# Graph network with max-pool SAGE, propagation, graph attention and mixture-of-experts layers

A Trainium2 kernel in raw Bass, and a series of changes to it. Each change is traced through the code, then its result is given.

The kernel counts edges into 625 by 625 matrices with one-hot matmuls, then runs two max-pooling SAGE layers, a propagation step, three attention layers and three mixture-of-experts layers. Each stage is a block with a separate program per engine: the tensor engine fills PSUM banks, the vector and scalar engines read them into SBUF, and gpsimd builds diagonals for row broadcasts. Explicit semaphores order the engines, usually raised by the last matmul of a group or by the instruction that empties a bank, and `Chain` gives the vector engine waits on its own results. SAGE keeps four rows in flight through a ring of PSUM regions and `masked` slots, and the expert stage alternates pairs of banks. Expert weights for the next layer are loaded over the current ones once the matmuls that read them have signalled.

## The inputs

The reference program's inputs, by name, type and shape:

~~~text
x: float32 [625, 128]
src: int32 [20625]
dst: int32 [20625]
L0_gnn_Wp1: float32 [128, 128]
L0_gnn_bp1: float32 [128]
L0_gnn_Ws1: float32 [128, 128]
L0_gnn_Wn1: float32 [128, 128]
L0_gnn_b1: float32 [128]
L0_gnn_Wp2: float32 [128, 128]
L0_gnn_bp2: float32 [128]
L0_gnn_Ws2: float32 [128, 128]
L0_gnn_Wn2: float32 [128, 128]
L0_gnn_b2: float32 [128]
L2_gnn_W0: float32 [128, 256]
L2_gnn_a_src0: float32 [4, 64]
L2_gnn_a_dst0: float32 [4, 64]
L2_gnn_b0: float32 [256]
L2_gnn_W1: float32 [256, 256]
L2_gnn_a_src1: float32 [4, 64]
L2_gnn_a_dst1: float32 [4, 64]
L2_gnn_b1: float32 [256]
L2_gnn_W2: float32 [256, 128]
L2_gnn_a_src2: float32 [1, 128]
L2_gnn_a_dst2: float32 [1, 128]
L2_gnn_b2: float32 [128]
L3_gnn_W_in: float32 [128, 256]
L3_gnn_b_in: float32 [256]
L3_gnn_router_W: float32 [3, 512, 8]
L3_gnn_router_b: float32 [3, 8]
L3_gnn_weak_W: float32 [3, 4, 256, 256]
L3_gnn_weak_b: float32 [3, 4, 256]
L3_gnn_strong_W1: float32 [3, 4, 256, 512]
L3_gnn_strong_b1: float32 [3, 4, 512]
L3_gnn_strong_W2: float32 [3, 4, 512, 256]
L3_gnn_strong_b2: float32 [3, 4, 256]
L3_gnn_conf_W: float32 [3, 256, 1]
L3_gnn_conf_b: float32 [3, 1]
L3_gnn_W_out: float32 [256, 128]
L3_gnn_b_out: float32 [128]
~~~

## The kernel

This version passes the check below. Parts that the changes do not touch are left out, as marked.

~~~python
from contextlib import ExitStack
import concourse.bass as bass
from concourse import mybir
N = 625
P = 125
T = N // P
E = 20625
CHUNKS = E // P
D = 128
FULL = 128
WIDE = 4 * P
EDGE = 512 - WIDE
HEADS = 4
HID = 256
LAYERS = 3
NEXP = 8
NW = 4
NS = 4
FF = 512
NEG_SLOPE = 0.2
BIG = 1.0e30
EPS = 1e-5
ALU = mybir.AluOpType
ACT = mybir.ActivationFunctionType
AX = mybir.AxisListType
# ... lines 26 to 30 left out
ROWS = ((0, WIDE), (WIDE, N))
class Chain:
    def __init__(self, eng, sem):
        self.eng, self.sem, self.done, self.loop = eng, sem, 0, 0
    def link(self, ins):
        self.done += 1
        ins.then_inc(self.sem, 1)
        self.eng.wait_ge(self.sem, self.loop + self.done)
    def enter(self, i, per_turn):
        self.start, self.per_turn = self.done, per_turn
        self.loop = i * per_turn
    def leave(self, turns):
        assert self.done - self.start == self.per_turn, self.done - self.start
        self.loop = 0
        self.done = self.start + turns * self.per_turn
def build(nc, a, out, stage=99):
    with ExitStack() as ctx:
        def sb(name, shape, dt=F32):
            return ctx.enter_context(nc.sbuf_tensor(name, shape, dt))
        def sem(name):
            return ctx.enter_context(nc.semaphore(name))
        psum = ctx.enter_context(nc.psum_tensor("psum", [FULL, 8 * 512], F32))
        def wide(b):
            return psum[:, b * 512 + EDGE:b * 512 + EDGE + N]
        def bank(b):
            return psum[:, b * 512:(b + 1) * 512]
# ... lines 57 to 62 left out
        count_loop = sb("count_loop", [P, T, N])
        no_edge_t = sb("no_edge_t", [P, T, N], BF16)
        recip_deg = sb("recip_deg", [P, T])
        xa = sb("xa", [P, T, D])
# ... lines 67 to 83 left out
        b_in = sb("b_in", [1, HID])
        w_router = sb("w_router", [FULL, LAYERS, 4, NEXP + 1])
        b_router = sb("b_router", [1, LAYERS, NEXP + 1])
        w_weak = sb("w_weak", [FULL, 2, NW, HID])
        b_weak = sb("b_weak", [P, LAYERS, NW * HID])
        w_strong1 = sb("w_strong1", [FULL, NS, 2, FF])
        b_strong1 = sb("b_strong1", [FULL, LAYERS, NS, 4])
        w_strong2 = sb("w_strong2", [FULL, NS, 4, HID])
        b_strong2 = sb("b_strong2", [NEXP, LAYERS, HID])
        w_out = sb("w_out", [FULL, 2, D])
        b_out = sb("b_out", [1, D])
        edges_loaded = sem("edges_loaded")
        x_loaded = sem("x_loaded")
        sage_loaded = sem("sage_loaded")
        gat_loaded = sem("gat_loaded")
        moe_loaded = sem("moe_loaded")
        weak_loaded = sem("weak_loaded")
        strong_loaded = [sem(f"strong{e}_loaded") for e in range(NS)]
        consts_ready = sem("consts_ready")
        dve_chain = sem("dve_chain")
        ln_var_ready = sem("ln_var_ready")
        ln_std_ready = sem("ln_std_ready")
        n_sage, n_gat, n_moe = [0], [0], [0]
        def layernorm_vector(chain, r, y, k):
            for t in range(T):
                last = nc.vector.bn_stats(ln_stats[:, t, :], r[:, t, :])
            chain.link(last)
            for t in range(T):
                last = nc.vector.bn_aggr(ln_mv[:, t, :], ln_stats[:, t, :])
# ... lines 113 to 120 left out
        def layernorm_scalar(k):
            nc.scalar.wait_ge(ln_var_ready, k)
            nc.scalar.activation(ln_std[:, :], ln_var[:, :], ACT.Sqrt).then_inc(ln_std_ready, 1)
        def dump(src):
            dumped = sem("dumped")
            with nc.Block() as block:
                @block.sync
                def _(sp):
                    sp.dma_start(out.rearrange("(t p) f -> p t f", p=P), src).then_inc(dumped, 16)
                    sp.wait_ge(dumped, 16)
        adjacency(nc, locals())
        if stage == 0:
# ... lines 133 to 146 left out
    def __init__(self, d):
        self.__dict__.update(d)
def adjacency(nc, names):
    g = Names(names)
    a = g.a
    TURN = 5
    TURNS = CHUNKS // TURN
    assert TURNS * TURN == CHUNKS
    with ExitStack() as ctx:
        def sb(name, shape, dt=F32):
            return ctx.enter_context(nc.sbuf_tensor(name, shape, dt))
        def sem(name):
            return ctx.enter_context(nc.semaphore(name))
# ... lines 160 to 165 left out
        onehot_ready = sem("onehot_ready")
        onehot_used = sem("onehot_used")
        counts_ready = sem("counts_ready")
        counts_copied_v = sem("counts_copied_v")
        counts_copied_s = sem("counts_copied_s")
        turned = sem("turned")
        turned_copied_v = sem("turned_copied_v")
        turned_copied_s = sem("turned_copied_s")
        ident_zero = sem("ident_zero")
        count_w = sem("count_w")
        pool_chain = sem("pool_chain")
        psum = g.psum
        def row_main(t):
            return psum[0:P, t * 512 + EDGE:(t + 1) * 512]
        def row_rest(t):
            b, k = (5, t) if t < 4 else (6, 0)
            return psum[0:P, b * 512 + EDGE + P * k:b * 512 + EDGE + P * (k + 1)]
        with nc.Block() as block:
            @block.sync
            def _(sp):
                for i, name in enumerate(("src", "dst")):
                    sp.dma_start(ends_i[:, i, :], a[name].rearrange("(p c) -> p c", c=CHUNKS)).then_inc(g.edges_loaded, 16)
                sp.dma_start(g.xa[:, :, :], a["x"].rearrange("(t p) f -> p t f", p=P)).then_inc(g.x_loaded, 16)
                for i, name in enumerate(("Wp1", "Ws1", "Wn1", "Wp2", "Ws2", "Wn2")):
                    sp.dma_start(g.w_sage[:, i, :], a["L0_gnn_" + name]).then_inc(g.sage_loaded, 16)
                for i, name in enumerate(("bp1", "b1", "bp2")):
                    sp.dma_start(g.b_sage[:, i:i + 1], a["L0_gnn_" + name].rearrange("(p o) -> p o", o=1)).then_inc(g.sage_loaded, 16)
                sp.dma_start(g.b_sage2[:, :], a["L0_gnn_b2"].rearrange("(o f) -> o f", o=1)).then_inc(g.sage_loaded, 16)
                for i, w in enumerate((g.w_gat0, g.w_gat1, g.w_gat2)):
                    sp.dma_start(w[:, :, :], a[f"L2_gnn_W{i}"].rearrange("(k p) f -> p k f", p=FULL)).then_inc(g.gat_loaded, 16)
                    for j, side in enumerate(("src", "dst")):
                        vec = a[f"L2_gnn_a_{side}{i}"].rearrange("h c -> (h c)")
                        sp.dma_start(g.att[i][:, j, :], vec.partition_broadcast(P)).then_inc(g.gat_loaded, 16)
                    sp.dma_start(g.b_gat[i][:, :], a[f"L2_gnn_b{i}"].partition_broadcast(P)).then_inc(g.gat_loaded, 16)
            @block.gpsimd
            def _(pool):
# ... lines 202 to 212 left out
                with nc.allow_non_contiguous_dma(reason="small weights, once"):
                    for l in range(LAYERS):
                        pool.dma_start(g.w_router[:, l, :, 0:NEXP], a["L3_gnn_router_W"][l].rearrange("(k p) e -> p k e", p=FULL)).then_inc(g.moe_loaded, 16)
                        pool.dma_start(g.w_router[:, l, 0:2, NEXP:NEXP + 1], a["L3_gnn_conf_W"][l].rearrange("(k p) e -> p k e", p=FULL)).then_inc(g.moe_loaded, 16)
                        pool.dma_start(g.b_strong1[:, l, :, :], a["L3_gnn_strong_b1"][l].rearrange("e (k p) -> p e k", p=FULL)).then_inc(g.moe_loaded, 16)
                    pool.dma_start(g.b_router[:, :, 0:NEXP], a["L3_gnn_router_b"].rearrange("(o l) e -> o l e", o=1)).then_inc(g.moe_loaded, 16)
                    pool.dma_start(g.b_router[:, :, NEXP:NEXP + 1], a["L3_gnn_conf_b"].rearrange("(o l) e -> o l e", o=1)).then_inc(g.moe_loaded, 16)
                    pool.dma_start(g.b_strong2[NW:NEXP, :, :], a["L3_gnn_strong_b2"].rearrange("l e f -> e l f")).then_inc(g.moe_loaded, 16)
                    pool.dma_start(g.b_weak[:, :, :], a["L3_gnn_weak_b"].rearrange("l e f -> l (e f)").partition_broadcast(P)).then_inc(g.moe_loaded, 16)
                    pool.dma_start(g.w_in[:, :], a["L3_gnn_W_in"]).then_inc(g.moe_loaded, 16)
# ... lines 223 to 234 left out
            def _(act):
                act.wait_ge(counts_ready, 1)
                for t in range(3):
                    nc.scalar.copy(g.count[:, t, 0:WIDE], row_main(t)).then_inc(counts_copied_s, 1)
                act.wait_ge(turned, 1)
                for t in range(3):
                    nc.scalar.copy(g.count_t[:, t, 0:WIDE], row_main(t)).then_inc(turned_copied_s, 1)
            @block.tensor
            def _(pe):
                def chunk(k, ready, start, stop):
                    pe.wait_ge(onehot_ready, ready)
                    for s in range(T):
                        lhs = onehot[:, k, 0, s * P:(s + 1) * P]
                        nc.tensor.matmul(row_main(s), lhs, onehot[:, k, 1, 0:WIDE], start=start, stop=stop,
                                         skip_group_check=True)
                        last = nc.tensor.matmul(row_rest(s), lhs, onehot[:, k, 1, WIDE:N],
                                                start=start and s in (0, 4), stop=stop, skip_group_check=True)
                    return last
# ... lines 253 to 269 left out
            def _(dve):
# ... lines 271 to 275 left out
                def chunk(k, c):
                    for side in range(2):
                        last = nc.vector.tensor_scalar(onehot[:, k, side, :], node[:, :], ends[:, side, ds(c, 1)],
                                                       None, ALU.is_equal)
                    last.then_inc(onehot_ready, 1)
# ... lines 281 to 288 left out
                def copy_rows(to, copied):
                    for t in (3, 4):
                        nc.vector.tensor_copy(to[:, t, 0:WIDE], row_main(t)).then_inc(copied, 1)
                    nc.vector.tensor_copy(to[:, 0:4, WIDE:N], rests).then_inc(copied, 1)
                    nc.vector.tensor_copy(to[:, 4, WIDE:N], row_rest(4)).then_inc(copied, 1)
# ... lines 294 to 298 left out
                nc.vector.tensor_scalar(g.has_edge_t[:, :, :], g.count_t[:, :, :], 1.0, None, ALU.min)
                nc.vector.tensor_scalar(g.no_edge_t[:, :, :], g.count_t[:, :, :], 0.0, -BIG, ALU.is_le, ALU.mult)
                chain.link(nc.vector.tensor_reduce(g.recip_deg[:, :], g.count_t[:, :, :], AX.X, ALU.add))
                chain.link(nc.vector.tensor_scalar(g.recip_deg[:, :], g.recip_deg[:, :], 1.0, None, ALU.max))
                nc.vector.reciprocal(g.recip_deg[:, :], g.recip_deg[:, :])
                for t in range(T):
                    block_t = g.no_edge_t[:, t, t * P:(t + 1) * P]
                    last = nc.vector.scalar_tensor_tensor(block_t, g.ident[0:P, 0:P], 0.0, block_t, ALU.is_equal, ALU.mult)
                chain.link(last)
                g.a["dve_links"] = chain.done
def sage(nc, names):
    g = Names(names)
    FIRST = 1
    BODY = 4
    TURNS = (P - FIRST) // BODY
    RING = 4
    with ExitStack() as ctx:
        def sb(name, shape, dt=F32):
            return ctx.enter_context(nc.sbuf_tensor(name, shape, dt))
        def sem(name):
            return ctx.enter_context(nc.semaphore(name))
        pool_t = sb("pool_t", [FULL, N])
        masked = sb("masked", [FULL, RING, N], BF16)
        staged = sb("staged", [FULL, T, BODY])
        agg_t = sb("agg_t", [FULL, T, P])
        turned = sem("sage_turned")
        x_t_ready = sem("sage_x_t_ready")
        pooled = sem("pooled")
        pool_ready = sem("pool_ready")
        row_ready = sem("row_ready")
        row_used = sem("row_used")
        row_seen = sem("row_seen")
        agg_ready = sem("agg_ready")
        summed = sem("sage_summed")
        psum = g.psum
        def row(k):
            return g.wide(2 * (k % RING))
        with nc.Block() as block:
            @block.sync
            def _(sp):
                w1 = g.a["L3_gnn_strong_W1"][0].rearrange("e (k p) f -> p e k f", p=FULL)
                w2 = g.a["L3_gnn_strong_W2"][0].rearrange("e (k p) f -> p e k f", p=FULL)
                for k in range(2):
                    sp.dma_start(g.w_weak[:, k, :, :], g.a["L3_gnn_weak_W"][0, :, k * FULL:(k + 1) * FULL, :].rearrange("e p f -> p e f")).then_inc(g.weak_loaded, 16)
                for e in range(NS):
                    sp.dma_start(g.w_strong1[:, e, :, :], w1[:, e, :, :]).then_inc(g.strong_loaded[e], 16)
                    sp.dma_start(g.w_strong2[:, e, :, :], w2[:, e, :, :]).then_inc(g.strong_loaded[e], 16)
            @block.tensor
            def _(pe):
# ... lines 348 to 352 left out
                for layer in range(2):
# ... lines 354 to 360 left out
                    def spread(k, p, t):
                        lhs = g.ident_bf[0:P, ds(p, 1)].broadcast_to([P, FULL])
                        for lo, hi in ROWS:
                            last = nc.tensor.matmul(row(k)[:, lo:hi], lhs, g.has_edge_t[:, t, lo:hi], start=True, stop=True)
                        last.then_inc(row_ready, 1)
                    for t in range(T):
                        if base + t - RING + 1 > 0:
                            pe.wait_ge(row_used, base + t - RING + 1)
                        spread(base + t, 0, t)
                    with pe.Fori(0, TURNS) as i:
                        for j in range(BODY):
                            for t in range(T):
                                k = base + T * FIRST + j * T + t
                                pe.wait_ge(row_used, i * (BODY * T) + (k - RING + 1))
                                spread(k, i * BODY + (FIRST + j), t)
                    pe.wait_ge(agg_ready, layer + 1)
# ... lines 377 to 390 left out
            def _(act):
                act.wait_ge(turned, 1)
                nc.scalar.copy(g.x_t[:, 0, :], g.wide(0)).then_inc(x_t_ready, 1)
                act.wait_ge(g.sage_loaded, 16 * 10)
                for layer in range(2):
                    act.wait_ge(pooled, layer + 1)
                    nc.scalar.activation(pool_t[:, :], g.wide(2), ACT.Relu, bias=g.b_sage[:, 2 * layer:2 * layer + 1]).then_inc(pool_ready, 1)
                    if layer == 0:
                        act.wait_ge(summed, 1)
                        nc.scalar.activation(g.x_t[:, 0, :], g.wide(0), ACT.Relu, bias=g.b_sage[:, 1:2]).then_inc(x_t_ready, 1)
                g.layernorm_scalar(1)
            @block.vector
            def _(dve):
                chain = Chain(dve, g.dve_chain)
                chain.done = g.a["dve_links"]
                for layer in range(2):
                    base = layer * N
                    dve.wait_ge(pool_ready, layer + 1)
                    def top(k, ready, to):
                        if ready is not None:
                            dve.wait_ge(row_ready, ready)
                            dve.sem_inc(row_seen, 1)
                        nc.vector.tensor_tensor_reduce(out=masked[:, k % RING, :], in0=row(k), in1=pool_t[:, :], scale=1.0, scalar=0.0,
                                                       op0=ALU.mult, op1=ALU.max, accum_out=to).then_inc(row_used, 1)
                    for t in range(T):
                        top(base + t, base + t + 1, staged[:, t, 0:1])
                    dve.wait_ge(row_used, base + T)
                    chain.link(nc.vector.tensor_copy(agg_t[:, :, 0:1], staged[:, :, 0:1]))
                    with dve.Fori(0, TURNS) as i:
                        chain.enter(i, 1)
                        for j in range(BODY):
                            for t in range(T):
# ... lines 423 to 433 left out
def propagate(nc, names):
    g = Names(names)
    with ExitStack() as ctx:
        def sb(name, shape, dt=F32):
            return ctx.enter_context(nc.sbuf_tensor(name, shape, dt))
        def sem(name):
            return ctx.enter_context(nc.semaphore(name))
# ... lines 441 to 447 left out
            def _(pool):
                pool.tensor_tensor(diag[:, :, :], g.ident[0:P, 0:P].unsqueeze(1).broadcast_to([P, T, P]),
                                   g.recip_deg[:, :].unsqueeze(2).broadcast_to([P, T, P]), ALU.mult).then_inc(diag_ready, 1)
            @block.tensor
            def _(pe):
                for s in range(T):
                    for d in range(T):
                        last = nc.tensor.matmul(g.bank(s)[0:P, 0:D], g.count_t[:, d, s * P:(s + 1) * P], g.xa[:, d, :],
                                                start=d == 0, stop=d == T - 1)
                last.then_inc(summed, 1)
                pe.wait_ge(diag_ready, 1)
                for t in range(T):
                    last = nc.tensor.matmul(g.wide(5)[0:P, t * P:(t + 1) * P], g.ones[0:P, 0:P], diag[:, t, :], start=True, stop=True)
                last.then_inc(spread, 1)
            @block.scalar
            def _(act):
                g.layernorm_scalar(2)
            @block.vector
            def _(dve):
                chain = Chain(dve, g.dve_chain)
                chain.done = g.a["dve_links"]
                dve.wait_ge(summed, 1)
                sums = psum[0:P, 0:T * 512].rearrange("p (t f) -> p t f", f=512)[:, :, 0:D]
                chain.link(nc.vector.tensor_tensor(g.res[:, :, :], sums, g.xa[:, :, :], ALU.add))
                chain.link(g.layernorm_vector(chain, g.res, g.xb, 2))
                dve.wait_ge(spread, 1)
                for t in range(T):
                    last = nc.vector.tensor_tensor(g.count[:, t, :], g.count[:, t, :], g.wide(5)[0:P, :], ALU.mult)
                chain.link(last)
                g.a["dve_links"] = chain.done
def gat(nc, names):
    g = Names(names)
    SHAPES = ((1, HEADS, HID // HEADS), (2, HEADS, HID // HEADS), (2, 1, D))
    SMAX, ATT, OUT = 0, (2, 4), 6
    with ExitStack() as ctx:
        def sb(name, shape, dt=F32):
            return ctx.enter_context(nc.sbuf_tensor(name, shape, dt))
        def sem(name):
            return ctx.enter_context(nc.semaphore(name))
        feats = [sb("feats4", [P, T, HEADS, HID // HEADS + 1]), sb("feats1", [P, T, 1, D + 1])]
        prod = sb("prod", [P, T, HID])
        src_score = sb("src_score", [P, T, HEADS])
        src_low = sb("src_low", [P, T, HEADS])
        dst_score = sb("dst_score", [P, T, HEADS])
        top = sb("top", [P, T])
        high_row = sb("high_row", [P, T])
        low_row = sb("low_row", [P, T])
        masked = sb("gat_masked", [P, T, N], BF16)
        diag_src = sb("diag_src", [P, T, P])
        diag_high = sb("diag_high", [P, T, P])
        diag_low = sb("diag_low", [P, T, P])
        score = sb("score", [P, T, N])
        prob = sb("prob", [P, T, N])
        recip = sb("recip", [P, T])
        heads_out = sb("heads_out", [P, T, HID])
        elu_e = sb("elu_e", [P, T, HID])
        ones_ready = sem("gat_ones_ready")
        turned = sem("gat_turned")
        x_t_ready_s = sem("gat_x_t_ready_s")
        x_t_ready_v = sem("gat_x_t_ready_v")
        feats_done = sem("feats_done")
        feats_ready = sem("feats_ready")
        src_score_ready = sem("src_score_ready")
        diag_src_ready = sem("diag_src_ready")
        src_spread = sem("src_spread")
        top_done = sem("top_done")
        spread_seen = sem("spread_seen")
        row_cols_ready = sem("row_cols_ready")
        diag_rows_ready = sem("diag_rows_ready")
        rows_spread = sem("rows_spread")
        low_ready = sem("low_ready")
        score_ready = sem("score_ready")
        exp_ready = sem("exp_ready")
        prob_ready = sem("prob_ready")
        heads_summed = sem("heads_summed")
        heads_copied = sem("heads_copied")
# ... lines 524 to 527 left out
        def ident_rows():
            return g.ident[0:P, 0:P].unsqueeze(1).broadcast_to([P, T, P])
        with nc.Block() as block:
# ... lines 531 to 537 left out
                    def source_diagonal(h, n):
                        pool.wait_ge(src_spread, n)
                        pool.tensor_tensor(diag_src[:, :, :], ident_rows(),
                                           src_score[:, :, ds(h, 1)].broadcast_to([P, T, P]), ALU.mult).then_inc(diag_src_ready, 1)
                    def row_diagonals(n):
                        pool.wait_ge(row_cols_ready, n + 1)
                        pool.wait_ge(rows_spread, n)
                        for diag, col in ((diag_high, high_row), (diag_low, low_row)):
                            last = pool.tensor_tensor(diag[:, :, :], ident_rows(),
                                                      col[:, :].unsqueeze(2).broadcast_to([P, T, P]), ALU.mult)
                        last.then_inc(diag_rows_ready, 1)
# ... lines 549 to 574 left out
                    def spread_source(n):
                        pe.wait_ge(diag_src_ready, n + 1)
                        pe.wait_ge(top_done, n)
                        for t in range(T):
                            last = nc.tensor.matmul(g.wide(SMAX)[0:P, t * P:(t + 1) * P], g.ones[0:P, 0:P], diag_src[:, t, :],
                                                    start=True, stop=True)
                        last.then_inc(src_spread, 1)
                    def spread_rows(n):
                        pe.wait_ge(diag_rows_ready, n + 1)
                        pe.wait_ge(score_ready, n * T)
                        pe.wait_ge(low_ready, n * T)
                        for b, diag in ((ATT[1], diag_low), (ATT[0], diag_high)):
                            for t in range(T):
                                last = nc.tensor.matmul(g.wide(b)[0:P, t * P:(t + 1) * P], g.ones[0:P, 0:P], diag[:, t, :],
                                                        start=True, stop=True)
                        last.then_inc(rows_spread, 1)
# ... lines 591 to 631 left out
                    def head(h, n):
                        act.wait_ge(rows_spread, n + 1)
                        act.wait_ge(prob_ready, n * T)
                        for s in range(T + 1):
                            if s < T:
                                nc.scalar.activation(score[:, s, :], g.wide(ATT[1])[0:P, :], ACT.Identity,
                                                     bias=src_low[:, s, ds(h, 1)]).then_inc(low_ready, 1)
                            if s > 0:
                                act.wait_ge(score_ready, n * T + s)
                                nc.scalar.activation(score[:, s - 1, :], score[:, s - 1, :], ACT.Exp).then_inc(exp_ready, 1)
# ... lines 642 to 654 left out
            def _(dve):
# ... lines 656 to 659 left out
                for layer, (KT, H, C) in enumerate(SHAPES):
# ... lines 661 to 664 left out
                        for h in range(H):
                            last = nc.vector.tensor_tensor(parts[:, :, h, :], x1[:, :, h, 0:C],
                                                           g.att[layer][:, side, h * C:(h + 1) * C].unsqueeze(1).broadcast_to([P, T, C]),
                                                           ALU.mult)
                        chain.link(last)
                        chain.link(nc.vector.tensor_reduce(to[:, :, 0:H], parts, AX.X, ALU.add))
                    nc.vector.tensor_scalar(src_low[:, :, 0:H], src_score[:, :, 0:H], NEG_SLOPE, None, ALU.mult).then_inc(src_score_ready, 1)
                    def maximum(h, n):
                        dve.wait_ge(src_spread, n + 1)
                        dve.sem_inc(spread_seen, 1)
                        for t in range(T):
                            last = nc.vector.tensor_tensor_reduce(out=masked[:, t, :], in0=g.wide(SMAX)[0:P, :], in1=g.no_edge_t[:, t, :],
                                                                  scale=1.0, scalar=-3.0e38, op0=ALU.add, op1=ALU.max,
                                                                  accum_out=top[:, t:t + 1])
                        last.then_inc(top_done, 1)
                        dve.wait_ge(top_done, n + 1)
                        dve.wait_ge(diag_rows_ready, n)
                        d_col = dst_score[:, :, ds(h, 1)].rearrange("p t o -> p (t o)")
                        chain.link(nc.vector.tensor_tensor(top[:, :], top[:, :], d_col, ALU.add))
                        chain.link(nc.vector.scalar_tensor_tensor(top[:, :], top[:, :], NEG_SLOPE, top[:, :], ALU.mult, ALU.max))
                        nc.vector.tensor_tensor(high_row[:, :], d_col, top[:, :], ALU.subtract)
                        nc.vector.scalar_tensor_tensor(low_row[:, :], d_col, NEG_SLOPE, top[:, :], ALU.mult, ALU.subtract).then_inc(row_cols_ready, 1)
# ... lines 687 to 723 left out
                    HC = H * C
# ... lines 725 to 735 left out
def moe(nc, names):
    g = Names(names)
    a = g.a
    MOE_LOADS = 16 * (3 * LAYERS + 8)
    WEAK_BANK, STRONG_BANK = 4, 6
    with ExitStack() as ctx:
        def sb(name, shape, dt=F32):
            return ctx.enter_context(nc.sbuf_tensor(name, shape, dt))
        def sem(name):
            return ctx.enter_context(nc.semaphore(name))
# ... lines 746 to 776 left out
        gate_ready = sem("gate_ready")
        gate_turned = sem("gate_turned")
        gate_t_ready = sem("gate_t_ready")
        weak_done = sem("weak_done")
        weak_read = sem("weak_read")
        hidden_done = sem("hidden_done")
        hidden_ready = sem("hidden_ready")
        strong_done = sem("strong_done")
        strong_read = sem("strong_read")
        weak_pair = sem("weak_pair")
# ... lines 787 to 792 left out
        psum = g.psum
        WPAIR = NW // 2
        with nc.Block() as block:
            @block.sync
            def _(sp):
                w1 = a["L3_gnn_strong_W1"].rearrange("l e (k p) f -> l e p k f", p=FULL)
                w2 = a["L3_gnn_strong_W2"].rearrange("l e (k p) f -> l e p k f", p=FULL)
                ww = a["L3_gnn_weak_W"].rearrange("l e (k p) f -> l k p e f", p=FULL)
                with sp.Fori(1, LAYERS) as l:
                    sp.wait_ge(weak_done, l * (T * WPAIR))
                    for k in range(2):
                        sp.dma_start(g.w_weak[:, k, :, :], ww[ds(l, 1), k].rearrange("l p e f -> p (l e) f")).then_inc(g.weak_loaded, 16)
                    for e in range(NS):
                        sp.wait_ge(strong_done, l * (NS * T) + (e + 1 - NS) * T)
                        sp.dma_start(g.w_strong1[:, e, :, :], w1[ds(l, 1), e].rearrange("l p k f -> p (l k) f")).then_inc(g.strong_loaded[e], 16)
                        sp.dma_start(g.w_strong2[:, e, :, :], w2[ds(l, 1), e].rearrange("l p k f -> p (l k) f")).then_inc(g.strong_loaded[e], 16)
                sp.wait_ge(y_ready, 1)
                sp.dma_start(g.out.rearrange("(t p) f -> p t f", p=P), y[:, :, :]).then_inc(stored, 16)
                sp.wait_ge(stored, 16)
            @block.gpsimd
            def _(pool):
                pool.memset(tri[:, :, :], 1.0).then_inc(tri_ready, 1)
                pool.wait_ge(tri_ready, 1)
                pool.affine_select(out=tri[:, :, :], in_=tri[:, :, :], compare_op=ALU.is_gt, fill=0.0, base=0,
                                   pattern=[[1, NEXP], [-1, NEXP]], channel_multiplier=0).then_inc(tri_ready, 1)
            @block.tensor
            def _(pe):
# ... lines 820 to 829 left out
                def turn_h(n):
                    pe.wait_ge(h_ready, n + 1)
                    for k in range(2):
                        for t in range(T):
                            last = nc.tensor.transpose(g.wide(2 * k)[:, t * P:(t + 1) * P],
                                                       h[:, t, k * FULL:(k + 1) * FULL], g.ident[0:P, 0:P])
                    last.then_inc(turned, 1)
                with pe.Fori(0, LAYERS) as l:
# ... lines 838 to 848 left out
                    for t in range(T):
                        to = g.bank(STRONG_BANK)[0:P, t * 16:t * 16 + NEXP + 1]
                        for k in range(4):
                            lhs = (g.x_t if k < 2 else agg_t)[:, k % 2, t * P:(t + 1) * P]
# ... lines 853 to 858 left out
                    for t in range(T):
                        for q in range(WPAIR):
                            n = t * WPAIR + q
                            if n >= 2:
                                pe.wait_ge(weak_read, l * (T * WPAIR) + (n - 1))
                            for k in range(2):
                                last = nc.tensor.matmul(g.bank(WEAK_BANK + n % 2)[0:P, :], agg_t[:, k, t * P:(t + 1) * P],
                                                        g.w_weak[:, k, 2 * q:2 * q + 2, :].rearrange("p e f -> p (e f)"),
                                                        start=k == 0, stop=k == 1)
                            last.then_inc(weak_done, 1)
                    pe.wait_ge(gate_ready, l + 1)
                    for t in range(T):
                        last = nc.tensor.transpose(g.wide(STRONG_BANK)[0:NEXP, t * P:(t + 1) * P], gate[:, t, :], g.ident[0:P, 0:P])
                    last.then_inc(gate_turned, 1)
                    for e in range(NS):
                        pe.wait_ge(g.strong_loaded[e], l * 32 + 32)
                        for m in range(4):
                            n = e * 4 + m
                            if n >= 2:
                                pe.wait_ge(hidden_ready, l * (NS * 4) + (n - 1))
                            for lo, hi in ROWS:
                                for k in range(2):
# ... lines 881 to 883 left out
                        if e == 0:
                            pe.wait_ge(gate_t_ready, l + 1)
                        pe.wait_ge(hidden_ready, l * (NS * 4) + (e * 4 + 4))
                        for t in range(T):
                            n = e * T + t
                            if n >= 2:
                                pe.wait_ge(strong_read, l * (NS * T) + (n - 1))
                            for k in range(4):
                                last = nc.tensor.matmul(g.bank(STRONG_BANK + n % 2)[0:P, 0:HID], hidden_t[:, k, t * P:(t + 1) * P],
                                                        g.w_strong2[:, e, k, :], start=k == 0, stop=k == 3)
                            last.then_inc(strong_done, 1)
                    pe.wait_ge(weak_read, l * (T * WPAIR) + T * WPAIR)
                    pe.sem_inc(bias_bank_seen, 1)
                    for t in range(T):
                        if t >= 2:
                            pe.wait_ge(bias_read, l * T + (t - 1))
                            pe.sem_inc(bias_bank_seen, 1)
                        nc.tensor.matmul(g.bank(WEAK_BANK + t % 2)[0:P, 0:HID], gate_t[:, t * P:(t + 1) * P],
                                         g.b_strong2[:, ds(l, 1), :].rearrange("p l f -> p (l f)"), start=True, stop=True).then_inc(bias_done, 1)
                turn_h(LAYERS)
                pe.wait_ge(h_t_ready_s, LAYERS + 1)
# ... lines 905 to 912 left out
            def _(act):
# ... lines 914 to 916 left out
                with act.Fori(0, LAYERS) as l:
# ... lines 918 to 922 left out
                    nc.scalar.activation(shifted[:, :, :], shifted[:, :, :], ACT.Exp)
                    nc.scalar.activation(conf[:, :], conf[:, :], ACT.Exp, scale=-1.0).then_inc(exps_ready, 1)
                    for e in range(NS):
                        for m in range(4):
                            n = e * 4 + m
                            act.wait_ge(hidden_done, l * (NS * 4) + (n + 1))
                            if m == 0:
                                act.wait_ge(strong_done, l * (NS * T) + e * T)
                            nc.scalar.activation(hidden_t[:, m, :], g.wide(2 * (n % 2)), ACT.Relu,
                                                 bias=g.b_strong1[:, ds(l, 1), e, m]).then_inc(hidden_ready, 1)
# ... lines 933 to 935 left out
            @block.vector
            def _(dve):
                chain = Chain(dve, g.dve_chain)
                chain.done = g.a["dve_links"]
                dve.wait_ge(g.moe_loaded, MOE_LOADS)
                dve.wait_ge(h_done, 1)
                nc.vector.tensor_copy(h[:, :, :], psum[0:P, 2 * 512:7 * 512].rearrange("p (t f) -> p t f", f=512)[:, :, 0:HID]).then_inc(h_ready, 1)
                dve.wait_ge(tri_ready, 2)
                with dve.Fori(0, LAYERS) as l:
                    chain.enter(l, 31)
                    dve.wait_ge(turned, l + 1)
                    nc.vector.tensor_copy(g.x_t[:, 1, :], g.wide(2)).then_inc(h_t_ready_v, 1)
                    dve.wait_ge(agg_done, l + 1)
                    nc.vector.tensor_copy(agg_t[:, 1, :], g.wide(6)).then_inc(agg_ready_v, 1)
                    dve.wait_ge(logits_done, l + 1)
                    chain.link(nc.vector.tensor_copy(logits[:, :, :], g.bank(STRONG_BANK)[0:P, 0:T * 16].rearrange("p (t e) -> p t e", e=16)[:, :, 0:NEXP + 1]))
                    lg = logits[:, :, 0:NEXP]
                    nc.vector.tensor_copy(conf[:, :], logits[:, :, NEXP])
                    chain.link(nc.vector.tensor_reduce(best[:, :], lg, AX.X, ALU.max))
                    nc.vector.tensor_tensor(shifted[:, :, :], lg, best[:, :].unsqueeze(2).broadcast_to([P, T, NEXP]), ALU.subtract).then_inc(shifted_ready, 1)
                    for t in range(T):
                        other = logits[:, t, 0:NEXP].unsqueeze(1).broadcast_to([P, NEXP, NEXP])
                        mine = logits[:, t, 0:NEXP].unsqueeze(2).broadcast_to([P, NEXP, NEXP])
                        nc.vector.tensor_tensor(beats[:, t, :, :], other, mine, ALU.is_gt)
                        last = nc.vector.tensor_tensor(ties[:, t, :, :], other, mine, ALU.is_equal)
# ... lines 961 to 969 left out
                    chain.link(nc.vector.reciprocal(total[:, :], total[:, :]))
                    nc.vector.tensor_tensor(gate[:, :, :], gate[:, :, :], total[:, :].unsqueeze(2).broadcast_to([P, T, NEXP]), ALU.mult).then_inc(gate_ready, 1)
                    chain.link(nc.vector.tensor_scalar(conf[:, :], conf[:, :], 1.0, None, ALU.add))
                    chain.link(nc.vector.reciprocal(conf[:, :], conf[:, :]))
                    for t in range(T):
                        for q in range(WPAIR):
                            n = t * WPAIR + q
                            dve.wait_ge(weak_done, l * (T * WPAIR) + (n + 1))
                            nc.vector.tensor_tensor(weak_sum[:, q, :], g.bank(WEAK_BANK + n % 2)[0:P, :],
                                                    g.b_weak[:, ds(l, 1), 2 * q * HID:(2 * q + 2) * HID].rearrange("p l f -> p (l f)"),
                                                    ALU.add).then_inc(weak_read, 1)
                            dve.wait_ge(weak_read, l * (T * WPAIR) + (n + 1))
                            for j in range(2):
                                e = 2 * q + j
# ... lines 984 to 986 left out
                            chain.link(last)
                            for j in range(2):
                                if 2 * q + j:
                                    add = nc.vector.tensor_tensor(moe_sum[:, t, :], moe_sum[:, t, :], weak_sum[:, q, j * HID:(j + 1) * HID], ALU.add)
                                    if j == 1:
                                        chain.link(add)
                                    else:
                                        add.then_inc(weak_pair, 1)
                                        dve.wait_ge(weak_pair, l * T + (t + 1))
                    dve.wait_ge(gate_turned, l + 1)
                    nc.vector.tensor_copy(gate_t[:, :], g.wide(STRONG_BANK)[0:NEXP, :]).then_inc(gate_t_ready, 1)
                    for e in range(NS):
                        for t in range(T):
                            n = e * T + t
                            dve.wait_ge(strong_done, l * (NS * T) + (n + 1))
                            if e:
                                dve.wait_ge(strong_read, l * (NS * T) + (n - T + 1))
                            nc.vector.scalar_tensor_tensor(moe_sum[:, t, :], g.bank(STRONG_BANK + n % 2)[0:P, 0:HID], gate[:, t, NW + e:NW + e + 1],
                                                           moe_sum[:, t, :], ALU.mult, ALU.add).then_inc(strong_read, 1)
                    for t in range(T):
                        dve.wait_ge(bias_done, l * T + (t + 1))
                        dve.wait_ge(strong_read, l * (NS * T) + NS * T)
                        nc.vector.tensor_tensor(moe_sum[:, t, :], g.bank(WEAK_BANK + t % 2)[0:P, 0:HID], moe_sum[:, t, :], ALU.add).then_inc(bias_read, 1)
                    dve.wait_ge(bias_read, l * T + T)
# ... lines 1011 to 1020 left out
_WEIGHTS_TURNED = ("L0_gnn_Wp1", "L0_gnn_Ws1", "L0_gnn_Wn1", "L0_gnn_Wp2", "L0_gnn_Ws2", "L0_gnn_Wn2")
def kernel(**inputs):
# ... lines 1023 to 1029 left out
    for name, value in inputs.items():
        v = _np.asarray(value)
        v = _np.ascontiguousarray(v.T if name in _WEIGHTS_TURNED else v)
        arrays[f"in_{name}"] = v
        aps[name] = nc.dram_tensor(f"in_{name}", v.shape, _mybir.dt.from_np(v.dtype), kind="ExternalInput").ap()
    out = nc.dram_tensor("out_x", (N, D), F32, kind="ExternalOutput").ap()
    build(nc, aps, out, STAGE)
    r = _run(nc, [arrays], core_ids=[0])
    return r.results[0]["out_x"]
STAGE = 99
~~~

## The check

Each version is built for the chip and then run in the instruction-level simulator with its race detector on. The run must end, and the outputs must be finite and agree with the reference within bounds. A version can fail by a data race (a PSUM bank conflict among them), a semaphore race, a deadlock, NaN or inf, wrong values, a read of memory that it has not written, or a refusal by the build. The simulator fills memory that was never written with NaN and refuses most reads of bytes that still belong to an earlier tile.

## Change 1, to the kernel above

~~~diff
--- before.py
+++ after.py
@@ -100,6 +100,8 @@
         weak_loaded = sem("weak_loaded")
         strong_loaded = [sem(f"strong{e}_loaded") for e in range(NS)]
         consts_ready = sem("consts_ready")
+        weak_used = sem("weak_used")
+        strong_used = sem("strong_used")
         dve_chain = sem("dve_chain")
         ln_var_ready = sem("ln_var_ready")
         ln_std_ready = sem("ln_std_ready")
@@ -799,11 +801,11 @@
                 w2 = a["L3_gnn_strong_W2"].rearrange("l e (k p) f -> l e p k f", p=FULL)
                 ww = a["L3_gnn_weak_W"].rearrange("l e (k p) f -> l k p e f", p=FULL)
                 with sp.Fori(1, LAYERS) as l:
-                    sp.wait_ge(weak_done, l * (T * WPAIR))
+                    sp.wait_ge(g.weak_used, l)
                     for k in range(2):
                         sp.dma_start(g.w_weak[:, k, :, :], ww[ds(l, 1), k].rearrange("l p e f -> p (l e) f")).then_inc(g.weak_loaded, 16)
                     for e in range(NS):
-                        sp.wait_ge(strong_done, l * (NS * T) + (e + 1 - NS) * T)
+                        sp.wait_ge(g.strong_used, l * NS + (e + 1 - NS))
                         sp.dma_start(g.w_strong1[:, e, :, :], w1[ds(l, 1), e].rearrange("l p k f -> p (l k) f")).then_inc(g.strong_loaded[e], 16)
                         sp.dma_start(g.w_strong2[:, e, :, :], w2[ds(l, 1), e].rearrange("l p k f -> p (l k) f")).then_inc(g.strong_loaded[e], 16)
                 sp.wait_ge(y_ready, 1)
@@ -866,6 +868,7 @@
                                                         g.w_weak[:, k, 2 * q:2 * q + 2, :].rearrange("p e f -> p (e f)"),
                                                         start=k == 0, stop=k == 1)
                             last.then_inc(weak_done, 1)
+                    nc.tensor.nop().then_inc(g.weak_used, 1)
                     pe.wait_ge(gate_ready, l + 1)
                     for t in range(T):
                         last = nc.tensor.transpose(g.wide(STRONG_BANK)[0:NEXP, t * P:(t + 1) * P], gate[:, t, :], g.ident[0:P, 0:P])
@@ -892,6 +895,7 @@
                                 last = nc.tensor.matmul(g.bank(STRONG_BANK + n % 2)[0:P, 0:HID], hidden_t[:, k, t * P:(t + 1) * P],
                                                         g.w_strong2[:, e, k, :], start=k == 0, stop=k == 3)
                             last.then_inc(strong_done, 1)
+                        nc.tensor.nop().then_inc(g.strong_used, 1)
                     pe.wait_ge(weak_read, l * (T * WPAIR) + T * WPAIR)
                     pe.sem_inc(bias_bank_seen, 1)
                     for t in range(T):
~~~

The change adds semaphores `weak_used` and `strong_used`, raised by tensor-engine `nop`s after each layer's weak matmuls and each expert's strong matmuls, and makes the sync engine's weight reloads wait on them. Two things are to be checked: whether the thresholds on both semaphores name the layer and expert whose weights are replaced, and whether each `nop` increment follows completion of the matmuls reading `g.w_weak`, `g.w_strong1` and `g.w_strong2`.

The sync engine's loop takes `l` = 1 and 2. Its wait on `g.weak_used` asks for `l`, and the tensor engine adds one per layer, so `l` = 1 stands for layer 0, whose weights are replaced. `l * NS + (e + 1 - NS)` equals 4(l - 1) + e + 1, which is expert `e` of the previous layer. Both thresholds name the right weights.

A layer has `T * WPAIR` = 10 weak groups of two matmuls. In layer 0, group 9 waits for `weak_read` at 8, which proves groups 0 to 7 complete. Next comes `nc.tensor.nop().then_inc(g.weak_used, 1)`. The Trainium skill's page "PSUM — Partial Sum Buffer" states that a nop runs on the sequencer, which waits only for dispatch of earlier instructions. Nothing orders groups 8 and 9 before the increment, so the reload of `g.w_weak` races with group 8's first matmul.

The `nop` after the strong matmuls leaves groups `t` = 3 and 4 unproven for `g.w_strong2`, but the weak reload is issued first.

Verdict: it fails with a data race.

Result: the version failed with a data race.

~~~text
RaceCondition: Single-core race (core 0)
WRITE(w_weak) without proper synchronization with prior op READ(w_weak) which is PE instruction #4730, but this WRITE is only synchronized with PE instructions through #4729. The current op is SDMA packets on HWDGE queue of SP (qSPDynamicHW) engines 0,1,2,3,4,5,6,7,8,9,10,11,12,13,14,15 (#35 on engine 0).
Prior Instruction I-2575 :  PE Matmult wait:S[weak_read]>=R[PE_tmp_2572] out=[dt.float32@psum_set+2048:[[4096, 125], [1, 512]]] in=[dt.float32@w_weak_set:[[2048, 128], [1, 512]], dt.float32@moe_agg_t_set+500:[[1250, 128], [1, 125]]] start_tensor_calc=True stop_tensor_calc=False tile_size=(128, 128) tile_position=(0, 0) 
[cut]
~~~

## Change 2, to the kernel above

~~~diff
--- before.py
+++ after.py
@@ -492,7 +492,7 @@
         top = sb("top", [P, T])
         high_row = sb("high_row", [P, T])
         low_row = sb("low_row", [P, T])
-        masked = sb("gat_masked", [P, T, N], BF16)
+        masked = sb("gat_masked", [P, N], BF16)
         diag_src = sb("diag_src", [P, T, P])
         diag_high = sb("diag_high", [P, T, P])
         diag_low = sb("diag_low", [P, T, P])
@@ -673,7 +673,7 @@
                         dve.wait_ge(src_spread, n + 1)
                         dve.sem_inc(spread_seen, 1)
                         for t in range(T):
-                            last = nc.vector.tensor_tensor_reduce(out=masked[:, t, :], in0=g.wide(SMAX)[0:P, :], in1=g.no_edge_t[:, t, :],
+                            last = nc.vector.tensor_tensor_reduce(out=masked[:, :], in0=g.wide(SMAX)[0:P, :], in1=g.no_edge_t[:, t, :],
                                                                   scale=1.0, scalar=-3.0e38, op0=ALU.add, op1=ALU.max,
                                                                   accum_out=top[:, t:t + 1])
                         last.then_inc(top_done, 1)
~~~

The change shrinks `masked` in `gat` from `T` slices to one and makes all `T` reduces in `maximum` write their elementwise output there. Two things are to be checked: whether no instruction, in the lines left out as well, relies on a separate slice of `masked` for each `t`, and whether successive writes of `masked` within one call of `maximum` are ordered against each other.

In the printed lines of `gat`, `masked` is declared and then named only as the `out=` of the reduce. What the following lines of `maximum` take is `top`, filled one column per `t` by `accum_out=top[:, t:t + 1]`. Those lines need no separate slice for its contents.

The loop issues five reduces, and each now writes the same 625 bf16 columns, 1250 bytes per partition. Only `last.then_inc(top_done, 1)` signals, after the loop, so the reduces for `t` = 0 to 3 raise nothing. The first wait on a vector result in `maximum` is `dve.wait_ge(top_done, n + 1)`, also after the loop. Between the reduces for `t` = 0 and `t` = 1 there is therefore no wait at all. The Trainium skill's page "VectorE: DVE Perf Modes" says the DRAIN between vector ops is no data-visibility fence, so program order alone leaves the two writes unordered.

On a chip the overwritten elementwise output would change no value that the printed lines use, but the check's race detector requires the order, and `masked` breaks it at `t` = 1 of the first call.

Verdict: it fails with a data race.

Result: the version failed with a data race.

~~~text
RaceCondition: Single-core race (core 0)
WRITE(gat_masked) without proper synchronization with prior op WRITE(gat_masked) which is DVE instruction #2969, but this WRITE is only synchronized with DVE instructions through #2968.
Prior Instruction I-1891 : DVE TENSOR_TENSOR_REDUCE_ADD_MAX out=[dt.bfloat16@gat_masked_set:[[625, 125], [1, 625]], dt.float32@top_set:[[5, 125], [1, 1]]] in=[dt.float32@psum_set+12:[[4096, 125], [1, 625]], dt.bfloat16@no_edge_t_set:[[3125, 125], [1, 625]], -300000000000000000000000000000000000000, 1] isa_opcode=174 verify=True op_name=TENSOR_TENSOR_REDUCE_ADD_MAX rd1_en=True subdim=0 shape=CustomDveShape.TTSS imm2=0.0 row=2 perf_max=0 stateful=False 
[cut]
~~~

## Change 3, to the kernel above

~~~diff
--- before.py
+++ after.py
@@ -492,7 +492,7 @@
         top = sb("top", [P, T])
         high_row = sb("high_row", [P, T])
         low_row = sb("low_row", [P, T])
-        masked = sb("gat_masked", [P, T, N], BF16)
+        masked = sb("gat_masked", [P, N], BF16)
         diag_src = sb("diag_src", [P, T, P])
         diag_high = sb("diag_high", [P, T, P])
         diag_low = sb("diag_low", [P, T, P])
@@ -511,7 +511,6 @@
         diag_src_ready = sem("diag_src_ready")
         src_spread = sem("src_spread")
         top_done = sem("top_done")
-        spread_seen = sem("spread_seen")
         row_cols_ready = sem("row_cols_ready")
         diag_rows_ready = sem("diag_rows_ready")
         rows_spread = sem("rows_spread")
@@ -671,9 +670,8 @@
                     nc.vector.tensor_scalar(src_low[:, :, 0:H], src_score[:, :, 0:H], NEG_SLOPE, None, ALU.mult).then_inc(src_score_ready, 1)
                     def maximum(h, n):
                         dve.wait_ge(src_spread, n + 1)
-                        dve.sem_inc(spread_seen, 1)
                         for t in range(T):
-                            last = nc.vector.tensor_tensor_reduce(out=masked[:, t, :], in0=g.wide(SMAX)[0:P, :], in1=g.no_edge_t[:, t, :],
+                            last = nc.vector.tensor_tensor_reduce(out=masked[:, :], in0=g.wide(SMAX)[0:P, :], in1=g.no_edge_t[:, t, :],
                                                                   scale=1.0, scalar=-3.0e38, op0=ALU.add, op1=ALU.max,
                                                                   accum_out=top[:, t:t + 1])
                         last.then_inc(top_done, 1)
~~~

The change shrinks `masked` in `gat` to one slice shared by the `T` reduces of `maximum`, and removes the semaphore `spread_seen` with its increment after the `src_spread` wait. Two things are to be checked: whether the reduces' successive writes of `masked` are ordered against each other, and whether the `src_spread` wait alone orders the tensor engine's writes of `g.wide(SMAX)` before every reduce that reads them.

`masked` now has 625 bf16 columns, and the `out=masked[:, :]` of all five reduces covers the same 1250 bytes per partition. The loop holds no wait, and only `last.then_inc(top_done, 1)` signals, for the reduce at `t` = 4. The vector engine's own wait, `dve.wait_ge(top_done, n + 1)`, stands after the loop. The Trainium skill's page "VectorE: DVE Perf Modes" says the DRAIN between vector ops is a start-to-start gap, no data-visibility fence. The write at `t` = 1 is thus unordered against the write at `t` = 0.

`spread_source` raises `src_spread` on the last of five matmuls, and the page "TensorE: Matmul & The Clock Gate" states that matmuls complete in program order. The wait for `n + 1` therefore covers all of `g.wide(SMAX)[0:P, :]`, and it stands before the first reduce, with the other four queued behind. The removed increment followed that wait, so this place holds.

The shared `masked` slot is a data race under the check, although the printed lines use only `top`, so a chip's values there would not suffer.

Verdict: it fails with a data race.

Result: the version failed with a data race.

~~~text
RaceCondition: Single-core race (core 0)
WRITE(gat_masked) without proper synchronization with prior op WRITE(gat_masked) which is DVE instruction #2969, but this WRITE is only synchronized with DVE instructions through #2968.
Prior Instruction I-1890 : DVE TENSOR_TENSOR_REDUCE_ADD_MAX wait:S[src_spread]>=1 out=[dt.bfloat16@gat_masked_set:[[625, 125], [1, 625]], dt.float32@top_set:[[5, 125], [1, 1]]] in=[dt.float32@psum_set+12:[[4096, 125], [1, 625]], dt.bfloat16@no_edge_t_set:[[3125, 125], [1, 625]], -300000000000000000000000000000000000000, 1] isa_opcode=174 verify=True op_name=TENSOR_TENSOR_REDUCE_ADD_MAX rd1_en=True subdim=0 shape=CustomDveShape.TTSS imm2=0.0 row=2 perf_max=0 stateful=False 
[cut]
~~~
